# A change to a kernel

A Trainium2 kernel in Tile for eight cores. Each change is traced through the code before it is run; then its result is given, and at the end why.

## The inputs

From the reference program:

~~~python
kernel_name = 'mk_adj_ffn_d1_adj_r2_437445'
~~~

The reference program's inputs, by name, type and shape, before any split over the cores:

~~~text
x: bfloat16 [2048, 512]
adj: bfloat16 [2048, 2048]
L0_gnn_W_seq: bfloat16 [512, 512]
L0_gnn_a1: bfloat16 [32]
L0_gnn_a2: bfloat16 [32]
L0_gnn_W_out: bfloat16 [512, 512]
L0_gnn_b_out: bfloat16 [512]
L0_ffn_gate: bfloat16 [8, 512]
L0_ffn_corr_bias: bfloat16 [8]
L0_ffn_w1: bfloat16 [8, 256, 256]
L0_ffn_w2: bfloat16 [8, 256, 256]
L0_ffn_fc1_w: bfloat16 [256, 512]
L0_ffn_fc2_w: bfloat16 [512, 256]
L0_ffn_up_w: bfloat16 [2048, 512]
L0_ffn_down_w: bfloat16 [512, 2048]
~~~

## The kernel

This version passes the check below. Parts that the changes do not touch are left out, as marked.

~~~python
import contextlib
import numpy as np
import ml_dtypes
import concourse.tile as tile
import concourse.bass as bass
from concourse import mybir
from concourse.libnrt import logical_to_physical_core_id, get_dma_mask_from_physical, PhysicalAddress
A = mybir.AluOpType
ACT = mybir.ActivationFunctionType
AX = mybir.AxisListType
bf = mybir.dt.bfloat16
hf = mybir.dt.float16
f32 = mybir.dt.float32
G = [list(range(8))]
ALL = ("core_a", "core_b", "hbm")
NA = 7
NV = 16 - NA
NP = 4
IT = [(0, 96), (96, 96), (192, 64)]
SLIM = 7.5
WLIM = 2.4
def input_shard_spec():
    return {
        "x": (ALL, None),
        "adj": (ALL, None),
        "L0_ffn_up_w": (ALL, None),
        "L0_ffn_down_w": (None, ALL),
        "L0_ffn_w1": (ALL, None, None),
        "L0_ffn_w2": (ALL, None, None),
        "L0_ffn_fc1_w": (ALL, None),
        "L0_ffn_fc2_w": (ALL, None),
    }
def _consts(nc):
# ... lines 34 to 54 left out
    idx[:] = np.tile(-np.arange(8) * 2.4e-7, 2)[None]
# ... lines 56 to 63 left out
def exact_attention(tc, ins, xall, ident, Em, hid, acc, accl, zp):
    nc = tc.nc
    V, S, T = nc.vector, nc.scalar, nc.tensor
    pid = V.partition_id()
    with tc.sbuf_pool(name="ex1", bufs=1) as e1:
        adjn = e1.tile([128, 2048], bf, name="exadj")
        Wb = adjn[:].rearrange("p (k d) -> p k d", k=4)
        nc.sync.dma_start(out=Wb, in_=ins["L0_gnn_W_seq"].rearrange("(k p) d -> p k d", p=128))
        W = e1.tile([128, 4, 512], f32, name="exW")
        V.tensor_copy(out=W[:], in_=Wb)
        ab = e1.tile([128, 2, 32], bf, name="exab")
        for q, nm in enumerate(("L0_gnn_a1", "L0_gnn_a2")):
            nc.sync.dma_start(out=ab[:, q, :], in_=ins[nm].rearrange("(o d) -> o d", o=1).broadcast_to([128, 32]))
        af = e1.tile([128, 2, 32], f32, name="exaf")
        V.tensor_copy(out=af[:], in_=ab[:])
        idf = e1.tile([128, 128], f32, name="exid")
        V.tensor_copy(out=idf[:], in_=ident)
        Eh = e1.tile([16, 128], f32, name="exE")
        eps = e1.tile([128, 1], f32, name="exeps")
        V.memset(eps[:], 1e-5)
        seq = e1.tile([128, 16, 512], f32, name="exseq")
        s2T = e1.tile([16, 2048], f32, name="exs2T")
        sc = e1.tile([128, 2048], f32, name="exsc")
        one = e1.tile([128, 512], f32, name="exone")
        xn = e1.tile([128, 512], f32, name="exxn")
        xnT = e1.tile([128, 4, 128], f32, name="exxnT")
        st = e1.tile([128, 6], f32, name="exst")
        mv = e1.tile([128, 2], f32, name="exmv")
        rs = e1.tile([128, 1], f32, name="exrs")
        sn = e1.tile([128, 2, 16], f32, name="exsn")
        s1 = e1.tile([128, 256], f32, name="exs1")
        den = e1.tile([128, 1], f32, name="exden")
        sh = e1.tile([128, 16, 32], f32, name="exsh")
        src = e1.tile([128, 512], bf, name="exsrc")
        y = e1.tile([128, 512], f32, name="exy")
        pT = e1.tile([128, 4, 128], f32, name="expT")
        sj = e1.tile([16, 512], f32, name="exsj")
        o = e1.tile([128, 32], f32, name="exo")
        shv = sh[:].rearrange("p a b -> p (a b)")
        ps = zp.tile([128, 1024], f32, name="z")[:, 0:512].rearrange("p (a b) -> p a b", a=4)
        po = zp.tile([128, 1024], f32, name="z")[:, 0:512]
# ... lines 105 to 128 left out
        with tc.For_i(0, 32, 1) as ih:
            it = ih // 16
            h = ih % 16
            nc.sync.dma_start(out=adjn[:, None, :], in_=adjv[:, bass.ds(it, 1), :])
            V.tensor_scalar(out=adjn[:], in0=adjn[:], scalar1=-1.0, scalar2=None, op0=A.add)
            V.tensor_copy(out=Eh[:], in_=Em[0:16, bass.ds(h * 128, 128)])
            V.tensor_copy(out=den[:], in_=s1[:, bass.ds(pid * 32 + ih, 1)])
            V.tensor_copy(out=sh[:], in_=seq[:, :, bass.ds(h * 32, 32)])
            with tc.For_i(0, 4, 1) as c:
                V.tensor_copy(out=sj[:], in_=s2T[:, bass.ds(c * 512, 512)])
                T.matmul(po, lhsT=Eh[:], rhs=sj[:], start=True, stop=True)
                V.tensor_scalar(out=y[:], in0=po, scalar1=den[:, 0:1], scalar2=None, op0=A.add)
                V.scalar_tensor_tensor(out=sc[:, bass.ds(c * 512, 512)], in0=y[:], scalar=0.2, in1=y[:], op0=A.mult, op1=A.max)
            V.scalar_tensor_tensor(out=sc[:], in0=adjn[:], scalar=65500.0, in1=sc[:], op0=A.mult, op1=A.add)
            V.tensor_reduce(out=rs[:], in_=sc[:], axis=AX.X, op=A.max)
            V.tensor_scalar(out=rs[:], in0=rs[:], scalar1=-1.0, scalar2=None, op0=A.mult)
            S.activation(out=sc[:], in_=sc[:], func=ACT.Exp, bias=rs[:, 0:1], scale=1.0)
            V.tensor_reduce(out=rs[:], in_=sc[:], axis=AX.X, op=A.add)
            V.reciprocal(out=rs[:], in_=rs[:])
            V.memset(o[:], 0.0)
            with tc.For_i(0, 16, 1) as k:
                V.tensor_copy(out=y[:, 0:128], in_=sc[:, bass.ds(k * 128, 128)])
                V.tensor_copy(out=y[:, 128:160], in_=shv[:, bass.ds(k * 32, 32)])
                T.transpose(ps[:, 0, :], y[:, 0:128], idf[:])
                V.tensor_copy(out=pT[:, 0, :], in_=ps[:, 0, :])
                T.matmul(po[:, 0:32], lhsT=pT[:, 0, :], rhs=y[:, 128:160], start=True, stop=True)
                V.tensor_tensor(out=o[:], in0=o[:], in1=po[:, 0:32], op=A.add)
            V.tensor_scalar(out=hidv[:, bass.ds(ih * 32, 32)], in0=o[:], scalar1=rs[:, 0:1], scalar2=None, op0=A.mult)
        for it in range(2):
# ... lines 158 to 162 left out
def kernel(tc, ins, outs):
    nc = tc.nc
    V, S, P, T, Y = nc.vector, nc.scalar, nc.gpsimd, nc.tensor, nc.sync
    c_a, c_r, c_b, c_f0, c_f1, c_i = _consts(nc)
    c_f = [c_f0, c_f0, c_f1]
    with tc.sbuf_pool(name="w", bufs=1) as w:
        att_scope, pre_scope = contextlib.ExitStack(), contextlib.ExitStack()
        attp = att_scope.enter_context(tc.sbuf_pool(name="att", bufs=1))
        prep = pre_scope.enter_context(tc.sbuf_pool(name="presb", bufs=1))
        def wt(shape, dt, name):
            return w.tile(shape, dt, name=name)
        def wa(shape, dt, name):
            return attp.tile(shape, dt, name=name)
        def wp(shape, dt, name):
            return prep.tile(shape, dt, name=name)
# ... lines 178 to 184 left out
        negidx = wt([128, 16], f32, "negidx")
        ones = wt([128, 128], bf, "ones")
        epsc = wt([128, 1], f32, "epsc")
        identh = wt([128, 128], hf, "identh")
# ... lines 189 to 191 left out
        hid = wt([128, 2, 512], hf, "hid")
        bad = wt([128, 4], f32, "bad")
        mw = wt([128, 2], f32, "mw")
        badh = wt([128, 1], bf, "badh")
        flag = wt([1, 1], mybir.dt.int32, "flag")
        Wseq = wp([128, 4, 512], bf, "Wseq")
        Rep = wp([32, 128], bf, "Rep")
        av = wp([32, 2], bf, "av")
        wn_up = wp([128, 2, 512], bf, "wn_up")
        wn_dn = wp([128, 4, 256], bf, "wn_dn")
        wn_1 = wp([128, 2, 256], bf, "wn_1")
        wn_2 = wp([128, 2, 256], bf, "wn_2")
        wn_f1 = wp([32, 512], bf, "wn_f1")
        wn_f2 = wp([64, 256], bf, "wn_f2")
        gate = wp([8, 512], bf, "gate")
        xT0 = wp([128, 4, 256], bf, "xT0")
        WT = wp([128, 4, 512], bf, "WT")
        cs = wp([128, 512], f32, "cs")
        adjn = wp([128, 2, 2048], bf, "adjn")
        rT = wp([128, 256], hf, "rT")
        rn = wp([128, 3, 16], hf, "rn")
        seq = [wp([128, 512], f32, f"seq{t}") for t in range(2)]
        At = [wa([n + 32, 2048], bf, f"At{k}") for k, (_, n) in enumerate(IT)]
        D = [wa([n + 32, NA * n], hf, f"D{k}") for k, (_, n) in enumerate(IT)]
        adjT = wa([128, 16, 256], bf, "adjT")
        VSl = [wa([128, 528], hf, f"VSl{t}") for t in range(2)]
        SVl = wa([128, 2, 2 * NV + 2], hf, "SVl")
# ... lines 219 to 223 left out
        Tn = wa([32, 256], bf, "Tn")
        Bl = wa([128, 3328], bf, "Bl")
        R = wa([128, NV, 256], hf, "R")
        ident = ca[:, 0:128]
        maskA = ca[:, 128:256].rearrange("p (k c) -> p k c", k=4)
        E = Em[:].rearrange("p (h c) -> p h c", h=16)
        manual = contextlib.ExitStack()
        manual.enter_context(tc.manual_schedule())
        psum_scope = contextlib.ExitStack()
        adp = psum_scope.enter_context(tc.psum_pool(name="adp", bufs=3, reuse_waits="tile"))
        with tc.psum_pool(name="pre", bufs=5, reuse_waits="tile") as pre:
            dps = adp.tile([128, 512], f32, name="dps", tag="atp")
            def pt(shape, dt, name):
                return pre.tile(shape, dt, name=name, tag="pre")
            def idle(n, cols=512):
                for _ in range(n):
                    T.matmul(dps[:, 0:cols], lhsT=warm[:, 0:128], rhs=warm[:, 0:cols], start=True, stop=True)
            V.memset(warm[:], 0.0)
            V.memset(Em[:], 0.0)
            V.memset(rT[:], 0.0)
            S.dma_start(out=ca[:], in_=c_a[:, :])
            Y.dma_start(out=xt[:], in_=ins["x"].rearrange("(t p) d -> p t d", p=128))
            wsv = ins["L0_gnn_W_seq"].rearrange("(k p) d -> p k d", p=128)
            S.dma_start(out=Wseq[:, 0:2], in_=wsv[:, 0:2])
            Y.dma_start(out=Wseq[:, 2:4], in_=wsv[:, 2:4])
            Y.dma_start(out=av[:, 1:2], in_=ins["L0_gnn_a2"].rearrange("(p o) -> p o", o=1))
            S.preload_act_table_set("natural_log_exp_and_others")
            P.memset(epsc[:], 1e-5)
            P.dma_start(out=Rep[:], in_=c_r[:, :])
            P.dma_start(out=av[:, 0:1], in_=ins["L0_gnn_a1"].rearrange("(p o) -> p o", o=1))
            P.memset(ones[:], 1.0)
            for it in range(2):
                Y.dma_start(out=adjn[:, it, :], in_=ins["adj"][it * 128:it * 128 + 128, :])
            for k, (i0, n) in enumerate(IT):
                Y.dma_start(out=At[k][0:n, :], in_=ins["adj"][i0:i0 + n, :])
            Y.dma_start(out=Em[0:16, :], in_=c_b[:, :])
            for k, (i0, n) in enumerate(IT):
                Y.dma_start(out=D[k][n:n + 32, :], in_=c_f[k][:, :])
            Y.dma_start(out=wn_up[:], in_=ins["L0_ffn_up_w"].rearrange("(t p) d -> p t d", p=128))
            Y.dma_start(out=wn_dn[:], in_=ins["L0_ffn_down_w"].rearrange("(t p) f -> p t f", p=128))
            Y.dma_start(out=wn_1[:], in_=ins["L0_ffn_w1"][0].rearrange("(t p) f -> p t f", p=128))
            Y.dma_start(out=wn_2[:], in_=ins["L0_ffn_w2"][0].rearrange("(t p) f -> p t f", p=128))
            Y.dma_start(out=wn_f1[:], in_=ins["L0_ffn_fc1_w"][:, :])
            Y.dma_start(out=wn_f2[:], in_=ins["L0_ffn_fc2_w"][:, :])
            Y.dma_start(out=gate[:], in_=ins["L0_ffn_gate"][:, :])
            Y.dma_start(out=Wout[:], in_=ins["L0_gnn_W_out"].rearrange("(k p) d -> p k d", p=128))
            Y.dma_start(out=bout[:], in_=ins["L0_gnn_b_out"].rearrange("(o d) -> o d", o=1))
            Y.dma_start(out=cbias[:], in_=ins["L0_ffn_corr_bias"].rearrange("(o d) -> o d", o=1).broadcast_to([128, 8]))
            Y.dma_start(out=negidx[:], in_=c_i[:, :])
            coll = tc.collective(
# ... lines 274 to 278 left out
            if True:
                V.tensor_copy(out=identh[:], in_=ident)
                V.memset(SVl[:, :, 2 * NV + 1:2 * NV + 2], 0.0)
                st = [wp([128, 6], f32, f"st{t}") for t in range(2)]
                mv = [wp([128, 2], f32, f"mv{t}") for t in range(2)]
                nm = [wp([128, 1], f32, f"nm{t}") for t in range(2)]
                rs = [wp([128, 1], f32, f"rs{t}") for t in range(2)]
                idle(6)
                xps = [pt([128, 4, 128], bf, f"xtp{t}") for t in range(2)]
                for t in range(2):
                    for dt in range(4):
                        T.transpose(xps[t][:, dt, :], xt[:, t, dt * 128:(dt + 1) * 128], ident)
                    S.copy(out=xT0[:, :, t * 128:(t + 1) * 128], in_=xps[t][:])
                for t in range(2):
                    V.bn_stats(out=st[t][:], in_=xt[:, t, :])
# ... lines 294 to 299 left out
                for t in range(2):
                    S.activation(out=rs[t][:], in_=rs[t][:], func=ACT.Exp, scale=-0.5)
                idle(4, 256)
                wps = [pt([128, 2, 512], bf, f"wtp{kk}") for kk in range(2)]
                for dt in range(4):
                    for kt in range(4):
                        T.transpose(wps[kt // 2][:, kt % 2, dt * 128:(dt + 1) * 128], Wseq[:, dt, kt * 128:(kt + 1) * 128], ident)
                arep = pt([128, 2], f32, "arep")
                T.matmul(arep[:], lhsT=Rep[:], rhs=av[:], start=True, stop=True)
                acol = wp([128, 2], f32, "acol")
                Ab = wp([128, 4, 32], bf, "Ab")
                S.copy(out=WT[:, 0, :], in_=wps[0][:, 0, :])
                V.tensor_copy(out=WT[:, 2, :], in_=wps[1][:, 0, :])
                S.copy(out=WT[:, 1, :], in_=wps[0][:, 1, :])
                V.tensor_copy(out=WT[:, 3, :], in_=wps[1][:, 1, :])
                V.tensor_copy(out=acol[:], in_=arep[:])
                for q in range(2):
                    V.tensor_scalar(out=Ab[:, :, q * 16:q * 16 + 16], in0=maskA[:, :, q * 16:q * 16 + 16], scalar1=acol[:, q:q + 1], scalar2=None, op0=A.mult)
                csp = pt([128, 512], f32, "csp")
                for dt in range(4):
                    T.matmul(csp[:], lhsT=ones[:], rhs=Wseq[:, dt, :], start=(dt == 0), stop=(dt == 3))
                S.copy(out=cs[:], in_=csp[:])
                sq = wp([128, 512], f32, "sq")
                cn = wp([128, 4], f32, "cn")
                def square(kt):
                    S.activation(out=sq[:], in_=WT[:, kt, :], func=ACT.Square, accum_out=cn[:, kt:kt + 1])
                square(0)
                idle(3, 256)
                wap = pt([128, 4, 32], f32, "wap")
                for dt in range(4):
                    for kt in range(4):
                        T.matmul(wap[:, dt, :], lhsT=WT[:, kt, dt * 128:(dt + 1) * 128], rhs=Ab[:, kt, :], start=(kt == 0), stop=(kt == 3))
                Wa = wp([128, 2, 4, 32], bf, "Wa")
                V.tensor_copy(out=Wa[:, 0], in_=wap[:])
                V.tensor_tensor(out=Wa[:, 1], in0=wap[:], in1=Wa[:, 0], op=A.subtract)
                sps = []
                def seq_mm(t):
                    sp = pt([128, 512], f32, f"sp{t}")
                    for dt in range(4):
                        T.matmul(sp[:], lhsT=xT0[:, dt, t * 128:(t + 1) * 128], rhs=Wseq[:, dt, :], start=(dt == 0), stop=(dt == 3))
                    sps.append(sp)
                seq_mm(0)
                cwp_ = pt([128, 32], f32, "cwp_")
                for q in range(2):
                    for dt in range(4):
                        T.matmul(cwp_[:], lhsT=ones[:], rhs=Wa[:, q, dt, :], start=(q + dt == 0), stop=(q + dt == 4))
                snp = pt([128, 2, 32], f32, "snp")
                for t in range(2):
                    for q in range(2):
                        for dt in range(4):
                            T.matmul(snp[:, t, :], lhsT=xT0[:, dt, t * 128:(t + 1) * 128], rhs=Wa[:, q, dt, :], start=(q + dt == 0), stop=(q + dt == 4))
                seq_mm(1)
                V.scalar_tensor_tensor(out=seq[0][:], in0=cs[:], scalar=nm[0][:, 0:1], in1=sps[0][:], op0=A.mult, op1=A.add)
                csa = wp([128, 32], f32, "csa")
                S.copy(out=csa[:], in_=cwp_[:])
                square(1)
                ss = [wp([128, 32], f32, f"ss{t}") for t in range(2)]
                tf = [wp([128, 16], f32, f"tf{t}") for t in range(2)]
                v2 = [wp([128, 16], f32, f"v2{t}") for t in range(2)]
# ... lines 359 to 362 left out
                for t in range(2):
                    V.scalar_tensor_tensor(out=ss[t][:], in0=csa[:], scalar=nm[t][:, 0:1], in1=snp[:, t, :], op0=A.mult, op1=A.add)
                for t in range(2):
                    V.tensor_scalar(out=ss[t][:], in0=ss[t][:], scalar1=rs[t][:, 0:1], scalar2=None, op0=A.mult)
# ... lines 367 to 380 left out
                def adj_mm(n):
                    for _ in range(n):
                        q, jj, it = adj_todo.pop(0)
                        if len(ap) <= q:
                            ap.append(adp.tile([128, 4, 256], bf, name="atp", tag="atp"))
                        j = q * 4 + jj
                        T.transpose(ap[q][:, jj, it * 128:(it + 1) * 128], adjn[:, it, j * 128:(j + 1) * 128], ident)
                def adj_copy(q, eng):
                    eng(out=adjT[:, q * 4:q * 4 + 4, :], in_=ap[q][:])
                blocks = []
                blocks += [(dt * 256 + ft * 128, wn_up[:, ft, dt * 128:(dt + 1) * 128], 128) for dt in range(4) for ft in range(2)]
                blocks += [(1024 + ft * 512 + dt * 128, wn_dn[:, dt, ft * 128:(ft + 1) * 128], 128) for ft in range(2) for dt in range(4)]
                blocks += [(2048 + lt * 256 + nt * 128, wn_1[:, nt, lt * 128:(lt + 1) * 128], 128) for lt in range(2) for nt in range(2)]
                blocks += [(2560 + nt * 256 + lt * 128, wn_2[:, lt, nt * 128:(nt + 1) * 128], 128) for nt in range(2) for lt in range(2)]
                blocks += [(3072 + dt * 32, wn_f1[:, dt * 128:(dt + 1) * 128], 32) for dt in range(4)]
                blocks += [(3200 + lt * 64, wn_f2[:, lt * 128:(lt + 1) * 128], 64) for lt in range(2)]
                blocks += [(3328 + dt * 8, gate[:, dt * 128:(dt + 1) * 128], 8) for dt in range(4)]
                def weights(i, ps):
                    c0 = i * 1024
                    while blocks and blocks[0][0] < c0 + 1024:
                        c, src, kp = blocks.pop(0)
                        T.transpose(ps[:, c - c0:c - c0 + kp], src, ident[0:kp, 0:kp])
                    return ps
                adj_mm(8)
                for t in range(2):
                    V.tensor_scalar(out=tb[t][:, 0], in0=tf[t][:], scalar1=-1.0, scalar2=None, op0=A.mult)
                tTp = pt([32, 256], bf, "tTp")
                for t in range(2):
                    V.scalar_tensor_tensor(out=tb[t][:, 1], in0=tf[t][:], scalar=-1.0, in1=tb[t][:, 0], op0=A.mult, op1=A.subtract)
                    T.transpose(tTp[:, t * 128:(t + 1) * 128], tb[t][:].rearrange("p a b -> p (a b)"), ident)
                for t in range(2):
                    V.tensor_reduce(out=SVl[:, t, 2 * NV:2 * NV + 1], in_=ss[t][:], axis=AX.X, op=A.max, apply_absolute_value=True)
                for t in range(2):
                    V.tensor_scalar(out=v2r[t][:], in0=v2[t][:], scalar1=rs[t][:, 0:1], scalar2=None, op0=A.mult)
                S.copy(out=Tn[:], in_=tTp[:])
                inc_s = cc.remote_dma_broadcast_einops(SV8[:].rearrange("p r t c -> p r (t c)"), SVl[:].rearrange("p t c -> p (t c)"),
                                                       remote_sem=cc.sems[7], repeat="R p f -> S p R f")
# ... lines 418 to 423 left out
                for t in range(2):
                    T.transpose(rTp[:, t * 128:(t + 1) * 128], rh[t][:], identh[:])
                S.copy(out=rT[0:16, :], in_=rTp[:])
                adj_copy(0, S.copy)
                adj_mm(8)
                inc = {}
                def values(t):
                    V.tensor_tensor(out=vsv[t][:, :, 0:32], in0=seq[t][:].rearrange("p (h e) -> p h e", e=32),
                                    in1=v2r[t][:, :, None].broadcast_to([128, 16, 32]), op=A.mult)
                    inc[1 + t] = cc.remote_dma_broadcast_einops(VS8[t][:], VSl[t][:], remote_sem=cc.sems[1 + t], repeat="R p f -> S p R f")
                def weighted(t):
                    P.tensor_tensor(out=TVl[t][:].rearrange("p (h e) -> p h e", e=33), in0=vsv[t][:, 0:NA, :],
                                    in1=SVs[:, t, :][:, :, None].broadcast_to([128, NA, 33]), op=A.mult)
                    inc[3 + t] = cc.remote_dma_broadcast_einops(TV8[t][:], TVl[t][:], remote_sem=cc.sems[3 + t], repeat="R p f -> S p R f")
                values(0)
                V.scalar_tensor_tensor(out=seq[1][:], in0=cs[:], scalar=nm[1][:, 0:1], in1=sps[1][:], op0=A.mult, op1=A.add)
                weighted(0)
                values(1)
# ... lines 442 to 448 left out
                def diag(k, eng):
                    i0, n = IT[k]
                    eng.tensor_tensor(out=D[k][0:n, :].rearrange("p (h i) -> p h i", h=NA),
                                      in0=identh[0:n, None, 0:n].broadcast_to([n, NA, n]),
                                      in1=rn[0:n, k, 0:NA][:, :, None].broadcast_to([n, NA, n]), op=A.mult)
                diag(0, V)
                diag(1, P)
                for hh in range(0, NV, 2):
                    m = min(2, NV - hh)
                    if hh == 8:
                        idle(1)
                    ps = pt([128, 2, 256], f32, f"Rp{hh}")
                    for q in range(m):
                        T.matmul(ps[:, q, :], lhsT=E[:, NA + hh + q, :], rhs=rT[:], start=True, stop=True)
                    S.copy(out=R[:, hh:hh + m, :], in_=ps[:, 0:m, :])
                diag(2, V)
                idle(2)
                adj_mm(8)
                cc.wait_inc(cc.sems[7], inc_s, acquire=[SV8[:]])
                cc.wait_inc(cc.sems[0], inc_t, acquire=[a[n:n + 32, :] for a, (_, n) in zip(At, IT)])
                cc.wait_inc(cc.sems[1], inc[1], acquire=[VS8[0][:]])
        with tc.psum_pool(name="z", bufs=2, reuse_waits="tile") as zp, tc.psum_pool(name="wtr", bufs=1, reuse_waits="tile") as wtr:
            pb = pre_scope.enter_context(tc.sbuf_pool(name="pb", bufs=3, reuse_waits="tile"))
            seen = set()
            def accum(it, h0, h1, lhsT, rhs):
                bank = 2 if h0 == 15 else it
                first = bank not in seen
                seen.add(bank)
                out = accl[:, it, :] if h0 == 15 else acc[it][:, h0 * 33:h1 * 33]
                T.matmul(out, lhsT=lhsT, rhs=rhs, start=first, stop=True, skip_group_check=True)
            order = [(t, r) for t in range(2) for r in range(8)]
            NS = len(order)
            lin = [(t, r, it) for t, r in order for it in range(2)]
            prev, late, small = None, None, []
            for n_ in range(NS):
                chunks = [[], [], []]
# ... lines 485 to 488 left out
                if n_ < NS:
                    t, r = order[n_]
                    jt = r * 2 + t
                    Pm = pb.tile([128, 16, 256], hf, name="Pm")
                    npool = NP if n_ < NS - 1 else 2
                    def cut(h0, h1):
                        V.tensor_tensor(out=Pm[:, h0:h1, :].rearrange("p h (i u) -> p h i u", u=2), in0=R[:, h0 - NA:h1 - NA, :].rearrange("p h (i u) -> p h i u", u=2),
                                        in1=SV8[:, r, t, 2 * (h0 - NA):2 * (h1 - NA)].rearrange("p (h u) -> p h u", u=2)[:, :, None, :].broadcast_to([128, h1 - h0, 128, 2]), op=A.max)
                    def mask(eng, h0, h1, Pm=Pm, jt=jt):
                        eng.tensor_tensor(out=Pm[:, h0:h1, :], in0=Pm[:, h0:h1, :], in1=adjT[:, jt, None, :].broadcast_to([128, h1 - h0, 256]), op=A.mult)
                    if n_ == 0:
                        cut(NA, NA + npool)
                        mask(P, NA, NA + npool)
                        cut(NA + npool, 16)
                    else:
                        cut(NA, 16)
                        mask(P, NA, NA + npool)
                    if n_ == 1:
                        adj_copy(2, V.tensor_copy)
                    if late is not None:
                        late()
                    for _ in range(2):
                        if small:
                            small.pop(0)()
                    def late(mask=mask, h0=NA + npool):
                        mask(V, h0, 16)
                if n_ == 1:
                    acc = [adp.tile([128, 495], f32, name=f"acc{k}", tag="atp") for k in range(2)]
                    acct = adp.tile([128, 72], f32, name="accl", tag="atp")
                    accl = acct[:, 0:66].rearrange("p (t e) -> p t e", t=2)
                    deg = acct[:, 66:70]
                for k, (i0, n) in enumerate(IT):
                    if n_ < NS:
                        z = zp.tile([128, 1024], f32, name="z")
                        tot = NA * n
                        if n_ == 0 and k == 0:
                            T.matmul(z[:, 0:512], lhsT=warm[:, 0:128], rhs=warm[:], start=True, stop=True)
                        for c0 in range(0, tot, 512):
                            c1 = min(tot, c0 + 512)
                            T.matmul(z[:, c0:c1], lhsT=At[k][:, jt * 128:(jt + 1) * 128], rhs=D[k][:, c0:c1], start=True, stop=True)
                        S.activation(out=Pm[:, 0:NA, i0:i0 + n], in_=z[:, 0:tot].rearrange("p (h i) -> p h i", h=NA), func=ACT.Relu)
                        if n_ == 0 and k == 0:
                            adj_mm(8)
                    if prev is not None:
                        for it, h in chunks[k]:
                            accum(it, h, h + 1, pm_[:, h, it * 128:it * 128 + 128], VS8[tp][:, rp_, h * 33:(h + 1) * 33])
                    if n_ >= 2 and k < 2:
                        for _ in range(1 + (n_ in (3, 4, 5, 6) and k == 0)):
                            if lin:
                                tl, rl, it = lin.pop(0)
                                accum(it, 0, NA, adjT[:, rl * 2 + tl, it * 128:it * 128 + 128], TV8[tl][:, rl, :])
                if n_ == 0:
                    adj_copy(3, S.copy)
                if n_ in (1, 3, 5):
                    b = n_ // 2
                    S.copy(out=Bl[:, b * 1024:b * 1024 + 1024], in_=wps_[:])
                if n_ in (0, 2, 4, 6):
                    wps_ = weights(n_ // 2, wtr.tile([128, 1024], bf, name="wtr"))
                if n_ == 7:
                    S.copy(out=Bl[:, 3072:3328], in_=wps_[:, 0:256])
                    S.copy(out=gT[:].rearrange("p k e -> p (k e)"), in_=wps_[:, 256:288])
                if n_ == 1:
                    cc.wait_inc(cc.sems[3], inc[3], acquire=[TV8[0][:]])
                if n_ == 2:
                    inc_x = cc.remote_dma_broadcast_einops(
                        xall[:].rearrange("p r t d -> p r (t d)"), xt[:].rearrange("p t d -> p (t d)"), remote_sem=cc.sems[6], repeat="R p f -> S p R f")
                    cc.wait_inc(cc.sems[2], inc[2], acquire=[VS8[1][:]])
                    cc.wait_inc(cc.sems[4], inc[4], acquire=[TV8[1][:]])
                if n_ == 8:
                    inc_b = cc.remote_dma_broadcast_einops(B8[:], Bl[:], remote_sem=cc.sems[5], repeat="R p f -> S p R f")
                if n_ in (7, 8):
                    square(n_ - 5)
                if 2 <= n_ < 10:
                    for j in range((n_ - 2) * 2, (n_ - 2) * 2 + 2):
                        for it in range(2):
                            T.matmul(deg[:, it:it + 1], lhsT=adjT[:, j, it * 128:it * 128 + 128], rhs=ones[:, 0:1], start=False, stop=True, skip_group_check=True)
                if n_ == 8:
                    sx = wt([128, 2], f32, "sx")
                    small.append(lambda: V.tensor_reduce(out=mw[:, 0:1], in_=cn[:], axis=AX.X, op=A.max))
                    small.append(lambda: V.tensor_reduce(out=sx[:, 0:1], in_=SV8[:, :, 0, 2 * NV], axis=AX.X, op=A.max))
                    small.append(lambda: V.tensor_scalar(out=bad[:, 2:3], in0=mw[:, 0:1], scalar1=WLIM, scalar2=None, op0=A.is_gt))
                    small.append(lambda: V.tensor_reduce(out=sx[:, 1:2], in_=SV8[:, :, 1, 2 * NV], axis=AX.X, op=A.max))
                    small.append(lambda: V.tensor_scalar(out=mw[:], in0=sx[:], scalar1=SLIM, scalar2=None, op0=A.is_gt))
                if n_ == 11:
                    small.append(lambda: V.tensor_scalar(out=bad[:, 0:2], in0=deg[:, 0:2], scalar1=0.5, scalar2=None, op0=A.is_lt))
                    small.append(lambda: V.tensor_tensor(out=bad[:, 3:4], in0=mw[:, 0:1], in1=mw[:, 1:2], op=A.add))
                    small.append(lambda: V.tensor_reduce(out=mw[:, 0:1], in_=bad[:], axis=AX.X, op=A.add))
                    small.append(lambda: V.tensor_copy(out=badh[:], in_=mw[:, 0:1]))
                if n_ == 13:
                    assert not small
                    T.matmul(deg[0:1, 2:3], lhsT=badh[:], rhs=ones[:, 0:1], start=False, stop=True, skip_group_check=True)
                if n_ == 14:
                    small.append(lambda: V.tensor_copy(out=flag[:], in_=deg[0:1, 2:3]))
                prev = (Pm, t, r, npool)
            late()
            rv = nc.values_load(flag[0:1, 0:1], min_val=0, max_val=1024)
            pm_, tp, rp_, np_ = prev
            for it in range(2):
                for tl, rl, i2 in [l for l in lin if l[2] == it]:
                    accum(it, 0, NA, adjT[:, rl * 2 + tl, it * 128:it * 128 + 128], TV8[tl][:, rl, :])
                if it == 0:
                    for i2 in range(2):
# ... lines 591 to 598 left out
            att_scope.close()
            with tc.If(rv > 0):
                exact_attention(tc, ins, xall, ident, Em, hid, acc, accl, zp)
            rc = [wt([128, 16], f32, f"rc{it}") for it in range(2)]
            for it in range(2):
# ... lines 604 to 608 left out
                V.tensor_tensor(out=hv[:, 0:15, :], in0=av_[:, :, 0:32], in1=rc[it][:, 0:15, None].broadcast_to([128, 15, 32]), op=A.mult)
        psum_scope.close()
        postp = att_scope.enter_context(tc.sbuf_pool(name="postsb", bufs=1, reuse_waits="tile"))
        rot = att_scope.enter_context(tc.sbuf_pool(name="rot", bufs=3, reuse_waits="tile"))
        def wq(shape, dt, name):
            return postp.tile(shape, dt, name=name)
# ... lines 615 to 628 left out
        with tc.psum_pool(name="pup", bufs=3, reuse_waits="tile") as pup, tc.psum_pool(name="ptr", bufs=2, reuse_waits="tile") as ptr, \
                tc.psum_pool(name="ppw", bufs=2, reuse_waits="tile") as ppw, tc.psum_pool(name="psm", bufs=1, reuse_waits="tile") as psm, \
                tc.manual_schedule(engines={mybir.EngineType.PE, mybir.EngineType.Activation, mybir.EngineType.DVE, mybir.EngineType.Pool}):
            dp2 = psm.tile([128, 512], f32, name="dps2", tag="sm")
            def idle(n, cols=256):
                for _ in range(n):
                    T.matmul(dp2[:, 0:cols], lhsT=warm[:, 0:128], rhs=warm[:, 0:cols], start=True, stop=True)
            pw = [ppw.tile([128, 512], f32, name="pw", tag="pw") for _ in range(2)]
            ex = [rot.tile([128, 512], f32, name="ex") for _ in range(2)]
# ... lines 638 to 642 left out
            for t in range(2):
                T.matmul(pw[t][:], lhsT=ones[0:1, :], rhs=bout[:], start=True, stop=False)
            def h_transpose(t, eng):
                ps = ptr.tile([128, 4, 128], hf, name="tr", tag="tr")
                for k in range(4):
                    T.transpose(ps[:, k, :], hid[:, t, k * 128:(k + 1) * 128], identh[:])
                eng(out=hidT[:, :, t * 128:(t + 1) * 128], in_=ps[:])
            def above(t):
                V.scalar_tensor_tensor(out=x1[:, t, :], in0=pw[t][:], scalar=0.0, in1=xm1[:, t, :], op0=A.max, op1=A.add)
            def project(t):
                for k in range(4):
                    T.matmul(pw[t][:], lhsT=hidT[:, k, t * 128:(t + 1) * 128], rhs=Wout[:, k, :], start=False, stop=(k == 3))
                above(t)
                S.activation(out=ex[t][:], in_=pw[t][:], func=ACT.Exp)
            for t in range(2):
                P.tensor_scalar(out=xm1[:, t, :], in0=xt[:, t, :], scalar1=-1.0, scalar2=None, op0=A.add)
            V.memset(x1[:, 0, :], 0.0)
            h_transpose(0, S.copy)
            idle(3)
            h_transpose(1, V.tensor_copy)
            project(0)
# ... lines 664 to 668 left out
            def below(t, **kw):
                V.scalar_tensor_tensor(out=x1[:, t, :], in0=ex[t][:], scalar=1.0, in1=x1[:, t, :], op0=A.min, op1=A.add, **kw)
            def rstd(t, var, scale):
                S.activation(out=rs[t][:], in_=var, func=ACT.Ln, bias=epsc[:, 0:1], scale=scale)
                S.activation(out=rs[t][:], in_=rs[t][:], func=ACT.Exp, scale=-0.5)
            def normal(t):
                V.tensor_scalar(out=xh[:, t, :], in0=x1[:, t, :], scalar1=nmu[t][:, 0:1], scalar2=rs[t][:, 0:1], op0=A.add, op1=A.mult)
            def residue(t):
                V.tensor_scalar(out=nm2[t][:], in0=nmu[t][:], scalar1=rs[t][:, 0:1], scalar2=None, op0=A.mult)
                S.activation(out=xf[t][:], in_=x1[:, t, :], func=ACT.Identity, bias=nm2[t][:, 0:1], scale=rs[t][:, 0:1])
            def residue2(t):
                V.tensor_tensor(out=xl[:, t, :], in0=xf[t][:], in1=xh[:, t, :], op=A.subtract)
            def transposed(src, dst, t, eng):
                ps = ptr.tile([128, 4, 128], hf, name="tr", tag="tr")
                for k in range(4):
                    T.transpose(ps[:, k, :], src[:, t, k * 128:(k + 1) * 128], identh[:])
                eng(out=dst[:, :, t * 128:(t + 1) * 128], in_=ps[:])
# ... lines 686 to 705 left out
            lp = pup.tile([128, 2, 256], f32, name="up", tag="up")
# ... lines 707 to 710 left out
            def up_group(m, eng):
                ps = pup.tile([128, 2, 256], f32, name="up", tag="up")
                for ft in range(2):
                    for k in range(4):
                        T.matmul(ps[:, ft, :], lhsT=B8[:, m, k * 256 + ft * 128:k * 256 + ft * 128 + 128], rhs=xT[:, k, :], start=(k == 0), stop=(k == 3))
                ru = rot.tile([128, 512], bf, name="ru")
                S.activation(out=ru[:], in_=ps[:].rearrange("p a b -> p (a b)"), func=ACT.Relu)
                eng.tensor_tensor(out=hs[:, 2 * m:2 * m + 2, :].rearrange("p a b -> p (a b)"), in0=ru[:], in1=ru[:], op=A.mult)
            def expert_up(e):
                ps = pup.tile([128, 2, 256], f32, name="up", tag="up")
                for nt in range(2):
                    for lt in range(2):
                        T.matmul(ps[:, nt, :], lhsT=B8[:, e, 2048 + lt * 256 + nt * 128:2048 + lt * 256 + nt * 128 + 128], rhs=lat[:, lt, :], start=(lt == 0), stop=(lt == 1))
                ru = rot.tile([128, 2, 256], bf, name="ru2")
                S.activation(out=ru[:], in_=ps[:], func=ACT.Relu)
                V.tensor_tensor(out=he[:, e, :, :], in0=ru[:], in1=ru[:], op=A.mult)
            def weigh(e):
                V.tensor_tensor(out=he[:, e], in0=he[:, e], in1=cwb[:, e, None, :].broadcast_to([128, 2, 256]), op=A.mult)
            lgp = psm.tile([128, 2, 8], f32, name="lgp", tag="sm")
# ... lines 730 to 739 left out
                def sm(shape, name, dt=f32):
                    return wq(shape, dt, name)
# ... lines 742 to 826 left out
            cwp = psm.tile([8, 2, 128], bf, name="cwp", tag="sm")
# ... lines 828 to 831 left out
            cwd = nc.dram_tensor("cwd", [8, 256], bf)
# ... lines 833 to 839 left out
            cps = [ppw.tile([128, 256], f32, name="pw", tag="pw") for lt in range(2)]
            def expert_down(e):
                for lt in range(2):
                    for nt in range(2):
                        T.matmul(cps[lt][:], lhsT=B8[:, e, 2560 + nt * 256 + lt * 128:2560 + nt * 256 + lt * 128 + 128], rhs=he[:, e, nt, :],
                                 start=(e == 0 and nt == 0), stop=(e == 7 and nt == 1))
            pieces = [(0, 0, 256), (0, 256, 512), (1, 0, 256), (1, 256, 512)]
            ops = {}
            def shared_down(i, m0, m1):
                t, d0, d1 = pieces[i]
                if i not in ops:
                    ops[i] = pup.tile([128, 256], f32, name="up", tag="up")
                for m in range(m0, m1):
                    c = 1024 + (m % 2) * 512
                    T.matmul(ops[i][:, 0:d1 - d0], lhsT=hs[:, m, t * 128:(t + 1) * 128], rhs=B8[:, m // 2, c + d0:c + d1], start=(m == 0), stop=False)
# ... lines 855 to 887 left out
~~~

## The check

Each version is built for the chip and then run in the instruction-level simulator with its race detector on. The run must end, and the outputs must be finite and agree with the reference within bounds. A version can fail by a data race, a semaphore race, a deadlock, NaN or inf, wrong values, a read of memory that it has not written, or a refusal by the build. The simulator fills memory that was never written with NaN and refuses most reads of bytes that still belong to an earlier tile. Tile gives a tile its slot at its first write; tiles of one tag take their slots in the order in which the code first writes them, while other ready work may be reordered; a deadlock over slots is found when the kernel is built.

## Change 1, to the kernel above

~~~diff
--- before.py
+++ after.py
@@ -231,7 +231,8 @@
         manual.enter_context(tc.manual_schedule())
         psum_scope = contextlib.ExitStack()
         adp = psum_scope.enter_context(tc.psum_pool(name="adp", bufs=3, reuse_waits="tile"))
-        with tc.psum_pool(name="pre", bufs=5, reuse_waits="tile") as pre:
+        wtr = psum_scope.enter_context(tc.psum_pool(name="wtr", bufs=1, reuse_waits="tile"))
+        with tc.psum_pool(name="pre", bufs=4, reuse_waits="tile") as pre:
             dps = adp.tile([128, 512], f32, name="dps", tag="atp")
             def pt(shape, dt, name):
                 return pre.tile(shape, dt, name=name, tag="pre")
@@ -252,6 +253,7 @@
             P.dma_start(out=Rep[:], in_=c_r[:, :])
             P.dma_start(out=av[:, 0:1], in_=ins["L0_gnn_a1"].rearrange("(p o) -> p o", o=1))
             P.memset(ones[:], 1.0)
+            Y.dma_start(out=wn_up[:], in_=ins["L0_ffn_up_w"].rearrange("(t p) d -> p t d", p=128))
             for it in range(2):
                 Y.dma_start(out=adjn[:, it, :], in_=ins["adj"][it * 128:it * 128 + 128, :])
             for k, (i0, n) in enumerate(IT):
@@ -259,7 +261,6 @@
             Y.dma_start(out=Em[0:16, :], in_=c_b[:, :])
             for k, (i0, n) in enumerate(IT):
                 Y.dma_start(out=D[k][n:n + 32, :], in_=c_f[k][:, :])
-            Y.dma_start(out=wn_up[:], in_=ins["L0_ffn_up_w"].rearrange("(t p) d -> p t d", p=128))
             Y.dma_start(out=wn_dn[:], in_=ins["L0_ffn_down_w"].rearrange("(t p) f -> p t f", p=128))
             Y.dma_start(out=wn_1[:], in_=ins["L0_ffn_w1"][0].rearrange("(t p) f -> p t f", p=128))
             Y.dma_start(out=wn_2[:], in_=ins["L0_ffn_w2"][0].rearrange("(t p) f -> p t f", p=128))
@@ -283,6 +284,20 @@
                 mv = [wp([128, 2], f32, f"mv{t}") for t in range(2)]
                 nm = [wp([128, 1], f32, f"nm{t}") for t in range(2)]
                 rs = [wp([128, 1], f32, f"rs{t}") for t in range(2)]
+                blocks = []
+                blocks += [(dt * 256 + ft * 128, wn_up[:, ft, dt * 128:(dt + 1) * 128], 128) for dt in range(4) for ft in range(2)]
+                blocks += [(1024 + ft * 512 + dt * 128, wn_dn[:, dt, ft * 128:(ft + 1) * 128], 128) for ft in range(2) for dt in range(4)]
+                blocks += [(2048 + lt * 256 + nt * 128, wn_1[:, nt, lt * 128:(lt + 1) * 128], 128) for lt in range(2) for nt in range(2)]
+                blocks += [(2560 + nt * 256 + lt * 128, wn_2[:, lt, nt * 128:(nt + 1) * 128], 128) for nt in range(2) for lt in range(2)]
+                blocks += [(3072 + dt * 32, wn_f1[:, dt * 128:(dt + 1) * 128], 32) for dt in range(4)]
+                blocks += [(3200 + lt * 64, wn_f2[:, lt * 128:(lt + 1) * 128], 64) for lt in range(2)]
+                blocks += [(3328 + dt * 8, gate[:, dt * 128:(dt + 1) * 128], 8) for dt in range(4)]
+                def weights(i, ps):
+                    c0 = i * 1024
+                    while blocks and blocks[0][0] < c0 + 1024:
+                        c, src, kp = blocks.pop(0)
+                        T.transpose(ps[:, c - c0:c - c0 + kp], src, ident[0:kp, 0:kp])
+                    return ps
                 idle(6)
                 xps = [pt([128, 4, 128], bf, f"xtp{t}") for t in range(2)]
                 for t in range(2):
@@ -315,6 +330,13 @@
                 V.tensor_copy(out=acol[:], in_=arep[:])
                 for q in range(2):
                     V.tensor_scalar(out=Ab[:, :, q * 16:q * 16 + 16], in0=maskA[:, :, q * 16:q * 16 + 16], scalar1=acol[:, q:q + 1], scalar2=None, op0=A.mult)
+                dg = wp([128, 2], f32, "dg")
+                tree = [adjn[:]]
+                for u in range(6):
+                    src, n = tree[-1], 1024 >> u
+                    dst = adjT[:, 8:16, :].rearrange("p j i -> p (j i)")[:, 0:2 * n].rearrange("p (t c) -> p t c", t=2) if u == 0 else wp([128, 2, n], bf, f"tree{u}")[:]
+                    P.tensor_tensor(out=dst, in0=src[:, :, 0:n], in1=src[:, :, n:2 * n], op=A.max)
+                    tree.append(dst)
                 csp = pt([128, 512], f32, "csp")
                 for dt in range(4):
                     T.matmul(csp[:], lhsT=ones[:], rhs=Wseq[:, dt, :], start=(dt == 0), stop=(dt == 3))
@@ -324,7 +346,7 @@
                 def square(kt):
                     S.activation(out=sq[:], in_=WT[:, kt, :], func=ACT.Square, accum_out=cn[:, kt:kt + 1])
                 square(0)
-                idle(3, 256)
+                wup = weights(0, wtr.tile([128, 1024], bf, name="wtr"))
                 wap = pt([128, 4, 32], f32, "wap")
                 for dt in range(4):
                     for kt in range(4):
@@ -349,6 +371,8 @@
                         for dt in range(4):
                             T.matmul(snp[:, t, :], lhsT=xT0[:, dt, t * 128:(t + 1) * 128], rhs=Wa[:, q, dt, :], start=(q + dt == 0), stop=(q + dt == 4))
                 seq_mm(1)
+                S.copy(out=Bl[:, 0:512], in_=wup[:, 0:512])
+                V.tensor_copy(out=Bl[:, 512:1024], in_=wup[:, 512:1024])
                 V.scalar_tensor_tensor(out=seq[0][:], in0=cs[:], scalar=nm[0][:, 0:1], in1=sps[0][:], op0=A.mult, op1=A.add)
                 csa = wp([128, 32], f32, "csa")
                 S.copy(out=csa[:], in_=cwp_[:])
@@ -387,20 +411,6 @@
                         T.transpose(ap[q][:, jj, it * 128:(it + 1) * 128], adjn[:, it, j * 128:(j + 1) * 128], ident)
                 def adj_copy(q, eng):
                     eng(out=adjT[:, q * 4:q * 4 + 4, :], in_=ap[q][:])
-                blocks = []
-                blocks += [(dt * 256 + ft * 128, wn_up[:, ft, dt * 128:(dt + 1) * 128], 128) for dt in range(4) for ft in range(2)]
-                blocks += [(1024 + ft * 512 + dt * 128, wn_dn[:, dt, ft * 128:(ft + 1) * 128], 128) for ft in range(2) for dt in range(4)]
-                blocks += [(2048 + lt * 256 + nt * 128, wn_1[:, nt, lt * 128:(lt + 1) * 128], 128) for lt in range(2) for nt in range(2)]
-                blocks += [(2560 + nt * 256 + lt * 128, wn_2[:, lt, nt * 128:(nt + 1) * 128], 128) for nt in range(2) for lt in range(2)]
-                blocks += [(3072 + dt * 32, wn_f1[:, dt * 128:(dt + 1) * 128], 32) for dt in range(4)]
-                blocks += [(3200 + lt * 64, wn_f2[:, lt * 128:(lt + 1) * 128], 64) for lt in range(2)]
-                blocks += [(3328 + dt * 8, gate[:, dt * 128:(dt + 1) * 128], 8) for dt in range(4)]
-                def weights(i, ps):
-                    c0 = i * 1024
-                    while blocks and blocks[0][0] < c0 + 1024:
-                        c, src, kp = blocks.pop(0)
-                        T.transpose(ps[:, c - c0:c - c0 + kp], src, ident[0:kp, 0:kp])
-                    return ps
                 adj_mm(8)
                 for t in range(2):
                     V.tensor_scalar(out=tb[t][:, 0], in0=tf[t][:], scalar1=-1.0, scalar2=None, op0=A.mult)
@@ -456,7 +466,7 @@
                 for hh in range(0, NV, 2):
                     m = min(2, NV - hh)
                     if hh == 8:
-                        idle(1)
+                        wps_ = weights(1, wtr.tile([128, 1024], bf, name="wtr"))
                     ps = pt([128, 2, 256], f32, f"Rp{hh}")
                     for q in range(m):
                         T.matmul(ps[:, q, :], lhsT=E[:, NA + hh + q, :], rhs=rT[:], start=True, stop=True)
@@ -467,7 +477,7 @@
                 cc.wait_inc(cc.sems[7], inc_s, acquire=[SV8[:]])
                 cc.wait_inc(cc.sems[0], inc_t, acquire=[a[n:n + 32, :] for a, (_, n) in zip(At, IT)])
                 cc.wait_inc(cc.sems[1], inc[1], acquire=[VS8[0][:]])
-        with tc.psum_pool(name="z", bufs=2, reuse_waits="tile") as zp, tc.psum_pool(name="wtr", bufs=1, reuse_waits="tile") as wtr:
+        with tc.psum_pool(name="z", bufs=2, reuse_waits="tile") as zp:
             pb = pre_scope.enter_context(tc.sbuf_pool(name="pb", bufs=3, reuse_waits="tile"))
             seen = set()
             def accum(it, h0, h1, lhsT, rhs):
@@ -533,17 +543,17 @@
                         for it, h in chunks[k]:
                             accum(it, h, h + 1, pm_[:, h, it * 128:it * 128 + 128], VS8[tp][:, rp_, h * 33:(h + 1) * 33])
                     if n_ >= 2 and k < 2:
-                        for _ in range(1 + (n_ in (3, 4, 5, 6) and k == 0)):
+                        for _ in range(1 + (n_ in (4, 7, 9, 11) and k == 0)):
                             if lin:
                                 tl, rl, it = lin.pop(0)
                                 accum(it, 0, NA, adjT[:, rl * 2 + tl, it * 128:it * 128 + 128], TV8[tl][:, rl, :])
                 if n_ == 0:
                     adj_copy(3, S.copy)
-                if n_ in (1, 3, 5):
-                    b = n_ // 2
+                if n_ in (1, 5):
+                    b = 1 + n_ // 5
                     S.copy(out=Bl[:, b * 1024:b * 1024 + 1024], in_=wps_[:])
-                if n_ in (0, 2, 4, 6):
-                    wps_ = weights(n_ // 2, wtr.tile([128, 1024], bf, name="wtr"))
+                if n_ in (3, 6):
+                    wps_ = weights(n_ // 3 + 1, wtr.tile([128, 1024], bf, name="wtr"))
                 if n_ == 7:
                     S.copy(out=Bl[:, 3072:3328], in_=wps_[:, 0:256])
                     S.copy(out=gT[:].rearrange("p k e -> p (k e)"), in_=wps_[:, 256:288])
@@ -558,10 +568,6 @@
                     inc_b = cc.remote_dma_broadcast_einops(B8[:], Bl[:], remote_sem=cc.sems[5], repeat="R p f -> S p R f")
                 if n_ in (7, 8):
                     square(n_ - 5)
-                if 2 <= n_ < 10:
-                    for j in range((n_ - 2) * 2, (n_ - 2) * 2 + 2):
-                        for it in range(2):
-                            T.matmul(deg[:, it:it + 1], lhsT=adjT[:, j, it * 128:it * 128 + 128], rhs=ones[:, 0:1], start=False, stop=True, skip_group_check=True)
                 if n_ == 8:
                     sx = wt([128, 2], f32, "sx")
                     small.append(lambda: V.tensor_reduce(out=mw[:, 0:1], in_=cn[:], axis=AX.X, op=A.max))
@@ -570,7 +576,8 @@
                     small.append(lambda: V.tensor_reduce(out=sx[:, 1:2], in_=SV8[:, :, 1, 2 * NV], axis=AX.X, op=A.max))
                     small.append(lambda: V.tensor_scalar(out=mw[:], in0=sx[:], scalar1=SLIM, scalar2=None, op0=A.is_gt))
                 if n_ == 11:
-                    small.append(lambda: V.tensor_scalar(out=bad[:, 0:2], in0=deg[:, 0:2], scalar1=0.5, scalar2=None, op0=A.is_lt))
+                    small.append(lambda: V.tensor_reduce(out=dg[:], in_=tree[-1], axis=AX.X, op=A.max))
+                    small.append(lambda: V.tensor_scalar(out=bad[:, 0:2], in0=dg[:], scalar1=0.5, scalar2=None, op0=A.is_lt))
                     small.append(lambda: V.tensor_tensor(out=bad[:, 3:4], in0=mw[:, 0:1], in1=mw[:, 1:2], op=A.add))
                     small.append(lambda: V.tensor_reduce(out=mw[:, 0:1], in_=bad[:], axis=AX.X, op=A.add))
                     small.append(lambda: V.tensor_copy(out=badh[:], in_=mw[:, 0:1]))
~~~

### Trace

1. Hunks in order.
 - PSUM: `wtr` (1 buffer) is opened beside `adp`; `pre` goes from 5 to 4 buffers.
 - The `wn_up` load moves ahead of the `adjn` loads on the same queue.
 - `blocks` and `weights` are defined earlier.
 - New `dg` [128,2] f32 and a six-level max tree on `P`: level 0 goes into `adjT[:, 8:16, :]`, levels 1 to 5 into new `prep` tiles `tree1`..`tree5`.
 - `idle(3, 256)` becomes `weights(0, ...)`; two copies put it into `Bl[:, 0:1024]`.
 - `idle(1)` at `hh == 8` becomes `weights(1, ...)`.
 - The later `wtr` pool is removed; the trips of the `lin` matmuls and of the `Bl` copies change.
 - The `deg[:, it:it + 1]` matmuls go.
 - At `n_ == 11`, the one lambda that read `deg` becomes two: a reduce into `dg` and a compare into `bad`.

2. PSUM banks. `atp` is 512 f32, one bank, times 3. `wtr` is 1024 bf16, 2 KiB, one bank. `pre` is 4. In the first phase 3+1+4 = 8 banks. In the second, `z` is 1024 f32, two banks, times 2: 3+1+4 = 8. This fits exactly.

3. Can four `pre` slots deadlock? First writes in printed order: xtp0, xtp1, wtp0, wtp1, arep, csp, wap, sp0, cwp_, snp, sp1, tTp, rTp, Rp0 to Rp8. Arep takes xtp0's slot, freed by the `xT0` copy. Wap can have the slot of wtp0, read by the `WT` copies 0 and 1 written above. At sp1 the live tiles are sp0, cwp_, snp and sp1, exactly four, because both `Wa` reads of wap precede it. TTp can have the slot of sp0, read by `V.scalar_tensor_tensor(out=seq[0][:]...` before it. Rp0 and Rp2 come after the `ss` reads of snp and the `seq[1]` read of sp1. Every release shown is written before the next claimant, so no cycle appears. Lines 367 to 380 and 418 to 423 are left out and could hold further tiles.

4. `wtr` rotation. The tile of `weights(0)` is read by the S copy of columns 0:512 and the V copy of 512:1024, both before `weights(1)` at `hh == 8`. At `n_ = 1`, b = 1+0 = 1 copies to 1024:2048. At `n_ = 3`, `weights(2)` takes columns 2048 to 3071; at `n_ = 5`, b = 2 copies them. At `n_ = 6`, index 6//3+1 = 3 gives the last tile, columns 3072 to 3359. At `n_ = 7` columns 0:256 and 256:288 are copied, and `inc_b` follows at `n_ = 8`. All 3328 columns of `Bl` are written before the broadcast.

5. The tree. `P.tensor_tensor` reads `adjn`, SBUF only, so GPSIMD is legal. Level 0: n = 1024, destination 2·1024 = 2048 elements, equal to 8·256 of `adjT[:, 8:16]`. Level 1 reads it back to 512 columns, and so on to n = 32 at u = 5. Does `adjT` get overwritten too early? `adj_copy(3, S.copy)` at `n_ = 0` and `adj_copy(2, ...)` at `n_ = 1` write those columns later in the code, and Tile's tracked dependencies place them after level 1's read. Each level keeps its partitions, and Tile's tracked dependencies also place each level after the one whose output it reads. No race here.

6. Meaning. The old degree was a row sum of `adj` tested `< 0.5`; the new value is the row maximum. If entries are 0 or 1 the test agrees. `tree[-1]` is [128,2,32]; reduced on X it gives `dg` [128,2], as `bad[:, 0:2]` needs.

7. The `deg` removal. `deg[0:1, 2:3]` is still written with `start=False` at `n_ = 13`. The bank's first `accum` with `h0 == 15` has `start=first`, which clears the bits of the whole bank, as the Trainium skill's PSUM page states. Column 68 is untouched between, so the matmul overwrites. Nothing printed still reads columns 66 and 67. Closed.

8. `lin`. The extra trips move to 4, 7, 9 and 11; leftovers are emitted after the loop by `for tl, rl, i2 in [l for l in lin if l[2] == it]`. From `n_ = 2` the TV8 parts with t = 0 are used, after `cc.wait_inc(cc.sems[3]...)` at `n_ = 1`. `lin` entries 16 onward have t = 1 and come well after `sems[4]`, waited at `n_ = 2`. Closed.

9. SBUF growth: tree1 to tree5 take 2048+1024+512+256+128 = 3968 bytes, plus 32 for `dg` (8, padded). The shapes of `B8`, `xall`, `VS8`, `TV8` and others stand on lines left out. Shapes implied by use give roughly 211,700 bytes for `w`, `att`, `prep` and `pb` before the change, against about 212,992 (208 KiB). That leaves a real question of space, but not a provable total.

10. The `small` list, whose length the code itself tests. At `n_ = 8`, five lambdas are appended after that trip's pops. Each trip pops at most two through `for _ in range(2): if small: small.pop(0)()`, and this runs before the appends of the trip.
 - `n_ = 9`: 5 to 3. `n_ = 10`: 3 to 1. `n_ = 11`: 1 to 0, then the append.
 - Appended at 11 before the change: compare, add, reduce, copy, four. `n_ = 12` leaves 2 and `n_ = 13` leaves 0, so `assert not small` held exactly.
 - Appended at 11 after the change: `dg` reduce, compare, `bad[:, 3:4]` add, `mw` reduce, `badh` copy, five. `n_ = 12`: 5 to 3. `n_ = 13`: 3 to 1.

11. Is anything else popping? No other printed line takes from `small`. Lines 485 to 488 stand between `chunks` and the trip's body and are not altered. An extra pop there is not shown. At `n_ = 13` the code then reaches `assert not small` with the lambda for `V.tensor_copy(out=badh[:], in_=mw[:, 0:1])` still queued. The assertion raises while the kernel is being traced. Without the assert, the matmul on `badh` would have been emitted before its writer, so the assert guards a real order.

12. Weighing. The assertion is certain on every schedule and falls during construction, before any simulation. The SBUF total is a second, unproved hazard that would also stop the build. The races, slots and PSUM bits examined close. The forecast is that the kernel does not build, stopped by its own check at `n_ = 13`.

Verdict before the run: the build refuses it (chance of passing: 3 in 100).

### Result

The version was refused by the build.

~~~text
AssertionError: tensor_tensor on nc.gpsimd: max with in0 dt.bfloat16, in1 dt.bfloat16 and out dt.bfloat16 has no Pool-engine datapath: with a floating-point out the Pool engine runs only pow, or add, subtract and mult on floating-point inputs (neuron-cc: NCC_IBIR766 "the Pool engine only supports pow/add/subtract/mult for float TensorTensor", or NCC_IXCG966 / NCC_IXCG083 when in0 is a 32- or 64-bit integer); use nc.vector.tensor_tensor
~~~

## Trying a fix

The message rejects `P.tensor_tensor(out=dst, ..., op=A.max)`: `tensor_tensor` on the Pool engine has no max for a floating output, and `adjn`, `adjT` and `tree{u}` are all bf16. Change 1 added this call. Add is allowed and keeps the tree on `P`: six levels sum 64 entries per column, and for a 0/1 adjacency every value up to 64 is exact in bf16, so the test `< 0.5` is unchanged. Steps 10 and 11 found a second fault that this one hides: five lambdas appended at `n_ == 11` leave one at `assert not small`. The `dg` reduce needs only the tree, so it moves to `n_ == 8`, where six are popped by trip 11. Step 9 leaves about 1,300 bytes against 4,000 added. Levels 1 to 4 can work in place in `adjT`; only the last needs a tile that outlives `adj_copy`.

~~~diff
--- before.py
+++ after.py
@@ -335,6 +335,11 @@
                 for u in range(6):
                     src, n = tree[-1], 1024 >> u
-                    dst = adjT[:, 8:16, :].rearrange("p j i -> p (j i)")[:, 0:2 * n].rearrange("p (t c) -> p t c", t=2) if u == 0 else wp([128, 2, n], bf, f"tree{u}")[:]
-                    P.tensor_tensor(out=dst, in0=src[:, :, 0:n], in1=src[:, :, n:2 * n], op=A.max)
+                    if u == 0:
+                        dst = adjT[:, 8:16, :].rearrange("p j i -> p (j i)")[:, 0:2 * n].rearrange("p (t c) -> p t c", t=2)
+                    elif u < 5:
+                        dst = src[:, :, 0:n]
+                    else:
+                        dst = wp([128, 2, n], bf, f"tree{u}")[:]
+                    P.tensor_tensor(out=dst, in0=src[:, :, 0:n], in1=src[:, :, n:2 * n], op=A.add)
                     tree.append(dst)
                 csp = pt([128, 512], f32, "csp")
@@ -576,6 +581,6 @@
                     small.append(lambda: V.tensor_reduce(out=sx[:, 1:2], in_=SV8[:, :, 1, 2 * NV], axis=AX.X, op=A.max))
                     small.append(lambda: V.tensor_scalar(out=mw[:], in0=sx[:], scalar1=SLIM, scalar2=None, op0=A.is_gt))
+                    small.append(lambda: V.tensor_reduce(out=dg[:], in_=tree[-1], axis=AX.X, op=A.max))
                 if n_ == 11:
-                    small.append(lambda: V.tensor_reduce(out=dg[:], in_=tree[-1], axis=AX.X, op=A.max))
                     small.append(lambda: V.tensor_scalar(out=bad[:, 0:2], in0=dg[:], scalar1=0.5, scalar2=None, op0=A.is_lt))
                     small.append(lambda: V.tensor_tensor(out=bad[:, 3:4], in0=mw[:, 0:1], in1=mw[:, 1:2], op=A.add))
~~~

Add with bf16 operands is on the message's own list. Six lambdas from `n_ == 8` go 4, 2, 0, and the four from 11 go 2, 0, so the assertion holds. In-place levels read and write the same elements within each partition, and `adj_copy` waits for them. The tree now adds about 160 bytes of SBUF. The remaining risk is that total, which rests on left-out shapes, and a race or slot fault not yet reached by the run. Chance of passing: 77 in 100.

The patched version passed the check.

The run confirms that the build accepts Pool's bf16 add and that the whole patch passes in the simulator; it was not run on a chip. The patch cures the fault and keeps the tree on `P`, giving up only the row maximum for partial row sums, which assumes 0/1 entries. The moved reduce and the in-place levels were not tested alone, and the space hunk rests on step 9's estimate from left-out shapes.

## Why change 1 failed

The rule that decides is the builder's, given in its message: on Pool, the operation has to suit the operand dtypes, and having every operand in SBUF is not enough. Before the change the degree was counted by TensorE matmuls into `deg`, and the printed Pool `tensor_tensor` lines, such as those in `weighted`, `diag` and `mask`, used only `A.mult`, which Pool runs on floating-point data.

On a chip. The build refuses this version, so no program exists and nothing reaches a chip.

The trace in hindsight. Right outcome by a wrong cause: the forecast rested on steps 10 and 11, the `small` count, while the build stopped earlier.

Step 5 is false where it says "SBUF only, so GPSIMD is legal": it checked where the operands lie and not the operation with their dtype. Step 12 is false where it says "stopped by its own check at `n_ = 13`": the Pool instruction is traced before the `n_` loop.

The recount of step 10 holds: five queued at 11, three after 12, one after 13, so `assert not small` would likely fail next (not run alone; lines 485 to 488 are unseen). The patched version lacks this: six queued at 8 go 4, 2, 0 by trip 11, and the four queued then go 2, 0. Step 9's 211,700 bytes was an estimate, which the results leave open.

To carry over. When a change puts a new `tensor_tensor` on `nc.gpsimd`, check the operation together with the operand dtypes, not only that the operands lie in SBUF. When it also adds an entry to a queue drained at a fixed rate, recount the queue up to the line that asserts it is empty.
